# A change to a kernel

A Trainium2 kernel in Tile. Each change is traced through the code before it is run; then its result is given, and at the end why.

## The inputs

The reference program's inputs, by name, type and shape:

~~~text
x: float32 [4, 512, 512]
itok_BxS_13_99985: int32 [4, 512]
ctx_2048: float32 [4, 512, 512]
L0_ffn_norm_w: float32 [512]
L0_ffn_gate_w: float32 [32, 512]
L0_ffn_w13: float32 [32, 512, 512]
L0_ffn_w2: float32 [32, 256, 512]
L0_ffn_shared_gate_w: float32 [512, 256]
L0_ffn_shared_up_w: float32 [512, 256]
L0_ffn_shared_down_w: float32 [256, 512]
~~~

## The kernel

This version passes the check below. Parts that the changes do not touch are left out, as marked.

~~~python
import math
from contextlib import ExitStack, nullcontext
import concourse.bass as bass
import concourse.tile as tile
from concourse import mybir
from concourse._compat import with_exitstack
F32 = mybir.dt.float32
I32 = mybir.dt.int32
U32 = mybir.dt.uint32
AF = mybir.ActivationFunctionType
ALU = mybir.AluOpType
AX = mybir.AxisListType
PSUM = bass.MemoryType.PSUM
DRAM = bass.MemoryType.DRAM
P = 128
T = 2048
D = 512
DC = D // P
GT = 4
G = T // (GT * P)
EX = 4
NT = T // P
XB = NT + EX - 1
E = 32
K = 4
C = 512
CM = 256
MJ = CM // P
I = 256
IC = I // P
SQ = 32
NB = 4
XA, XWA = 6, 64
XZ, XWB = 18, 32
XPA, XPB = P // XWA, P // XWB
NXA = XA // XPA
NX = NXA + (XZ - XA) // XPB
LOW = ((26, 240), (29, 228))
SL = CM + XWA
NS = E * SL
RW = D + 2 * K + 1
FAR = 20000.0
PAD = NB * P
F16 = mybir.dt.float16
TOKENS_PER_EXPERT = 25000 // EX
LN_EPS = 1e-5
RMS_EPS = 1e-6
EXP_ZERO = -87.33654
# ... lines 49 to 64 left out
):
    nc = tc.nc
    const = ctx.enter_context(tc.tile_pool(name="const", bufs=1))
    dram = ctx.enter_context(tc.tile_pool(name="dram", bufs=1, space=DRAM))
    keep = ctx.enter_context(tc.tile_pool(name="keep", bufs=1))
    small = ctx.enter_context(tc.tile_pool(name="small", bufs=2))
    ps_t = ctx.enter_context(tc.tile_pool(name="ps_t", bufs=2, space=PSUM))
    ps_m = ctx.enter_context(tc.tile_pool(name="ps_m", bufs=3, space=PSUM))
    ps_o = ctx.enter_context(tc.tile_pool(name="ps_o", bufs=2, space=PSUM))
    ps_s = ctx.enter_context(tc.tile_pool(name="ps_s", bufs=1, space=PSUM))
    second = ctx.enter_context(ExitStack())
    mid = second.enter_context(tc.tile_pool(name="mid", bufs=2, side="right"))
    cols = second.enter_context(tc.tile_pool(name="cols", bufs=2, side="right"))
    first = ctx.enter_context(ExitStack())
    ctx_pool = first.enter_context(tc.tile_pool(name="ctx", bufs=1))
    xpool = first.enter_context(tc.tile_pool(name="xpool", bufs=2))
    h_dram = dram.tile([T, RW], F32, name="h_dram")
    s_dram = dram.tile([NS + T * K, RW], F32, name="s_dram")
    eo_last = dram.tile([E, D], F32, name="eo_last")
    tok_sb = const.tile([P, NT], I32, name="tok_sb")
    nc.sync.dma_start(tok_sb, tok)
    acc = keep.tile([P, NT, D], F32, name="acc")
    cT = ctx_pool.tile([P, EX, DC, D], F32, name="cT")
    def context(e):
        return nc.sync.dma_start(cT[:, e], ctxT[e].rearrange("(c p) f -> p c f", p=P))
    matrices = [context(e) for e in range(EX - 1)]
    gate_sb = const.tile([P, DC, E], F32, name="gate_sb")
    nw = const.tile([P, DC], F32, name="nw")
    nwq = const.tile([P, DC], F32, name="nwq")
    shw13 = keep.tile([P, DC, 2 * I], F32, name="shw13")
    shw2 = keep.tile([P, IC, D], F32, name="shw2")
    none = ctx_pool.tile([P, NB, RW], F32, name="none")
    def second_inputs(after_):
        for dst_, src in (
            (nw, norm_w),
            (nwq, norm_wq),
            (gate_sb, gateT.rearrange("(c p) e -> p c e", p=P)),
            (shw13[:, :, :I], sh_gate.rearrange("(c p) f -> p c f", p=P)),
            (shw13[:, :, I:], sh_up.rearrange("(c p) f -> p c f", p=P)),
            (shw2, sh_down.rearrange("(c p) d -> p c d", p=P)),
            (out[T:, :].rearrange("(p j) d -> p j d", j=NB), none[:, :, :D]),
        ):
            behind(nc.sync.dma_start(dst_, src), after_, mybir.DependencyClass.Sync)
    def const_iota(shape, pattern, name, base=0, channel=0):
        t = const.tile(shape, F32, name=name)
        nc.gpsimd.iota(t, pattern, base=base, channel_multiplier=channel, allow_small_or_imprecise_dtypes=True)
        return t
    iota_q = const_iota([P, P], [[1, P]], "iota_q")
    row_b = const_iota([P, XB], [[P, XB]], "row_b", channel=1)
    tok1 = const_iota([P, NT], [[1, NT]], "tok1", base=1, channel=NT)
    ones16 = const.tile([P, P], F16, name="ones16")
    nc.vector.memset(ones16, 1.0)
    tri16 = const.tile([P, P], F16, name="tri16")
    nc.vector.tensor_scalar(tri16, iota_q, row_b[:, 0:1], None, ALU.is_gt)
    iota16 = const.tile([P, P], F16, name="iota16")
    nc.vector.tensor_copy(iota16, iota_q)
    tok16 = const.tile([P, NT], F16, name="tok16")
    nc.vector.tensor_copy(tok16, tok1)
    ident = const.tile([P, P], F32, name="ident")
    at_hand = nc.vector.tensor_scalar(ident, iota_q, row_b[:, 0:1], None, ALU.is_equal)
    mhalf = const.tile([P, 2, GT], F32, name="mhalf")
    nc.vector.memset(mhalf, -0.5)
    early = const.tile([P, 1], F32, name="early")
    nc.scalar.activation(early, mhalf[:, 0, 0:1], AF.Silu)
    iota_e = const_iota([P, E], [[1, E]], "iota_e")
    spare = const_iota([P, NT, K], [[K * P, NT], [P, K]], "spare", base=NS, channel=1)
    nc.gpsimd.memset(none, 0.0)
    nc.gpsimd.iota(
        none[:, :, RW - 1 :], [[1, NB], [0, 1]], base=T, channel_multiplier=NB, allow_small_or_imprecise_dtypes=True
    )
    minus = const.tile([P, 2], F32, name="minus")
    nc.vector.memset(minus, -1.0)
    euler = const.tile([P, GT, K], F32, name="euler")
    nc.vector.memset(euler, math.e)
    def rank_rows(after_):
        rank_x = const_iota([P, NX], [[XPA, NX]], "rank_x")
        nc.gpsimd.iota(
            rank_x[:, NXA:], [[XPB, NX - NXA]], base=XA, channel_multiplier=0, allow_small_or_imprecise_dtypes=True
        )
        part = const.tile([P, 2], F32, name="part")
# ... lines 145 to 154 left out
    def split(s, pool, name, block=F32):
        shape = list(s.shape)
        si = pool.tile(shape, I32, tag="si" + name, name="si")
        nc.vector.tensor_copy(si, s)
        both = []
        for op, by, n, dtype in ((ALU.arith_shift_right, 7, "blk", block), (ALU.bitwise_and, P - 1, "row", F32)):
            vi = pool.tile(shape, I32, tag="vi" + n + name, name="vi")
            nc.vector.tensor_single_scalar(vi, si, by, op)
            v = pool.tile(shape, dtype, tag=n + name, name=f"{n}_{name}")
            nc.vector.tensor_copy(v, vi)
            both.append(v)
        return both
    def behind(ins, other, kind=mybir.DependencyClass.NoSync):
        tc.add_manual_dep(
            ins.ins,
            other.ins.name,
            mybir.DependencyInfo(kind, mybir.DependencyReason.DATA),
            reason="order",
        )
    def apart(ins, others, reason):
        for o in others:
            tc.declare_no_dep(ins.ins, o.ins, reason=reason)
    ge = ctx_pool.tile([P, EX + 1, NT], F16, name="ge")
# ... lines 178 to 183 left out
    xm = ctx_pool.tile([P, EX, NT], F16, name="xm")
# ... lines 185 to 187 left out
    pc_ = ps_s.tile([n, 1], F32, tag="sm", name="pc_")
    nc.tensor.matmul(pc_, xm_, ones16[:, 0:1], start=True, stop=True)
    cb = ctx_pool.tile([n, P], F16, name="cb")
    nc.vector.tensor_copy(cb, pc_.to_broadcast([n, P]))
    px = ps_o.tile([P, n], F32, tag="po", name="px")
    nc.tensor.matmul(px, tri16, xm_, start=True, stop=False)
    nc.tensor.matmul(px, cb, tri16[:n, :n], start=False, stop=True)
    pf = ps_m.tile([P, EX + 1], F32, tag="mm", name="pf")
    nc.tensor.matmul(pf, cb, tri16[:n, 0 : n + 1 : NT], start=True, stop=True)
    xv = ctx_pool.tile([P, EX, NT], F32, name="xv")
    nc.vector.tensor_tensor(xv, px.rearrange("p (e t) -> p e t", e=EX), xm, ALU.mult)
    xrow = const.tile([P, NT], F32, name="xrow")
    nc.vector.tensor_reduce(xrow, xv.rearrange("p e t -> p t e"), AX.X, ALU.add)
    xblk, xq = split(xrow, ctx_pool, "x", F16)
    xa = ctx_pool.tile([P, NT, P], F16, name="xa")
    xbt = ctx_pool.tile([P, NT, NT], F16, name="xbt")
    xb16 = ctx_pool.tile([P, NT, NT], F16, name="xb16")
    nc.vector.tensor_tensor(
        xbt,
        iota16[:, :NT].unsqueeze(1).to_broadcast([P, NT, NT]),
        xblk.unsqueeze(2).to_broadcast([P, NT, NT]),
        ALU.is_equal,
    )
    nc.vector.tensor_tensor(xb16, xbt, tok16.unsqueeze(2).to_broadcast([P, NT, NT]), ALU.mult)
    pi = ps_s.tile([P, NT], F32, tag="sm", name="pi")
    for i in range(NT):
        nc.vector.tensor_scalar(xa[:, i, :], iota16, xq[:, i : i + 1], None, ALU.is_equal)
        nc.tensor.matmul(pi, xa[:, i, :], xb16[:, i, :], start=(i == 0), stop=(i == NT - 1))
    xtok = const.tile([P, NT], I32, name="xtok")
    sorted_ = nc.vector.tensor_scalar(xtok, pi, -1.0, None, ALU.add)
    idle_ = ps_m.tile([P, GT * P], F32, tag="mm", name="idle_")
    def turn_over(n, after_):
        for q in range(n):
            ins = nc.tensor.matmul(
                idle_,
                xa[:, q, :],
                xa[:, 4 * (q % 4) : 4 * (q % 4) + 4, :].rearrange("p i t -> p (i t)"),
                start=True,
                stop=True,
            )
            behind(ins, after_, mybir.DependencyClass.Sync)
    turn_over(10, sorted_)
    fi = ctx_pool.tile([P, EX - 1], I32, name="fi")
    behind(nc.vector.tensor_scalar(fi, pf[:, 1:EX], float(T - 1), None, ALU.min), sorted_)
    nc.vector.tensor_single_scalar(fi, fi, 7, ALU.arith_shift_right)
    fe = ctx_pool.tile([P, EX - 1], F32, name="fe")
    nc.vector.tensor_tensor(fe, fi, iota_e[:, 1:EX], ALU.add)
    xb = ctx_pool.tile([P, XB, EX - 1], F32, name="xb")
    nc.vector.tensor_tensor(
        xb,
        iota_e[:, :XB].unsqueeze(2).to_broadcast([P, XB, EX - 1]),
        fe.unsqueeze(1).to_broadcast([P, XB, EX - 1]),
        ALU.is_ge,
    )
    be = ctx_pool.tile([P, XB], F32, name="be")
    nc.vector.tensor_reduce(be, xb, AX.X, ALU.add)
    be_i = ctx_pool.tile([P, XB], I32, name="be_i")
    nc.vector.tensor_copy(be_i, be)
    bl_i = ctx_pool.tile([P, XB], I32, name="bl_i")
    nc.vector.tensor_tensor(bl_i, iota_e[:, :XB], be, ALU.subtract)
    xs_ = ctx_pool.tile([P, EX + 1], F32, name="xs_")
    nc.vector.tensor_copy(xs_, pf)
    xw = ctx_pool.tile([P, XB], F32, name="xw")
    nc.vector.scalar_tensor_tensor(xw, be, -float(P), row_b, ALU.mult, ALU.add)
    valid = ctx_pool.tile([P, XB], F32, name="valid")
# ... lines 253 to 258 left out
    xmv = ctx_pool.tile([P, NT, 2], F32, name="xmv")
    xr = ctx_pool.tile([P, NT], F32, name="xr")
    loads, roots, powers, reads, adds_x, fronts = [], [], [], [], [], []
    on_pool = []
    def in_turn(ins):
        if on_pool:
            behind(ins, on_pool[-1])
        on_pool.append(ins)
    def x_block(j):
        ins = nc.gpsimd.indirect_dma_start(
            out=acc[:, j, :],
            out_offset=None,
            in_=x,
            in_offset=bass.IndirectOffsetOnAxis(ap=xtok[:, j : j + 1], axis=0),
        )
        apart(ins, reads + adds_x, "of blocks before")
        loads.append(ins)
        in_turn(ins)
    def x_moments(j):
        st = small.tile([P, nc.vector.BN_STATS_DIM], F32, tag="st", name=f"st_a{j}")
        ins = nc.vector.bn_stats(st, acc[:, j, :])
        nc.vector.bn_aggr(xmv[:, j, :], st)
        return ins
    def x_root(j, n=1):
        js = slice(j, j + n)
        ve = small.tile([P, GT], F32, tag="ve", name="ve")
        nc.vector.tensor_scalar(ve[:, :n], xmv[:, js, 1], LN_EPS, None, ALU.add)
        ins = nc.gpsimd.tensor_tensor(xr[:, js], ve[:, :n], mhalf[:, 0, :n], ALU.pow)
        apart(ins, powers, "of blocks before")
        roots.extend([ins] * n)
        in_turn(ins)
    def queued(after_):
        return tc.issue_after(after_.ins) if after_ is not None else nullcontext()
    downs, ups_, turned, turns, halves = [], [], [], [], []
    off = {}
    hn_, xT_, aT_, ups, made, held = {}, {}, {}, {}, {}, {}
    copies = []
    regs = {}
    def x_registers(b):
# ... lines 298 to 301 left out
        with queued(downs[-1] if downs else None):
            off[b] = nc.tensor.value_load(be_i[0:1, b : b + 1], min_val=0, max_val=min(b, EX - 1))
        with queued(adds_x[-1] if adds_x else halves[-1] if halves else None):
            dv = nc.vector.value_load(bl_i[0:1, b : b + 1], min_val=0, max_val=NT - 1)
# ... lines 306 to 310 left out
    def hold(b):
# ... lines 312 to 316 left out
        held[b] = ctx_pool.tile([P, DC, D], F32, tag="held", name=f"held{b}", bufs=2)
# ... lines 318 to 324 left out
    def x_norm(b):
# ... lines 326 to 328 left out
        rv = xpool.tile([P, 2], F32, tag="rv", name="rv", bufs=3)
# ... lines 330 to 335 left out
        hn_[b] = xpool.tile([P, D], F32, tag="hn", name="hn")
# ... lines 337 to 359 left out
    def turn_block(src, tag, name, eng, after_=None):
        t = xpool.tile([P, DC, P], F32, tag=tag, name=name)
        if eng is None:
            n, copies = DC // 2, []
            for h, copy in ((0, nc.scalar.copy), (n, nc.vector.tensor_copy)):
                tp = ps_t.tile([P, n, P], F32, tag="tp", name="tp")
# ... lines 366 to 371 left out
        tp = ps_t.tile([P, DC, P], F32, tag="tp", name="tp")
# ... lines 373 to 379 left out
    def up(b, fs, after_=None):
        if fs[0] == 0:
            ups[b] = ps_m.tile([P, DC, P], F32, tag="mm", name="pp")
# ... lines 383 to 395 left out
    def gate(b):
        s = xpool.tile([P, DC, P], F32, tag="s", name="s")
        nc.scalar.activation(s, ups[b], AF.Silu)
        aT_[b] = xpool.tile([P, DC, P], F32, tag="aT", name="aT")
        made[b] = nc.vector.tensor_tensor(aT_[b], s, ups[b], ALU.mult)
    def down(b):
        po = ps_o.tile([P, D], F32, tag="po", name="po")
# ... lines 403 to 422 left out
    def xattn():
        def fetched(*js):
            for j in js:
                x_block(j)
# ... lines 427 to 457 left out
        for b in range(XB):
            j = GT * (b // 2 + 1)
            if j < NT and b % 2 == 0:
                for i in range(j, j + GT):
                    st = x_moments(i)
                    if i == GT:
                        behind(st, made[0])
                x_root(j, GT)
                if j == GT:
# ... lines 467 to 469 left out
            if b + 3 < XB:
                x_norm(b + 3)
                if not b:
                    behind(powers[-1], made[0])
            if 0 < b < XB - 2:
                hold(b + 2)
# ... lines 476 to 498 left out
            for late_, what in ((3, spread), (4, number)):
                if j >= late_ and (j - late_) % GT == GT - 1:
                    if what is number:
                        count((j - late_) // GT)
                    what((j - late_) // GT)
    hs, h2T, tops = {}, {}, {}
    row_puts, out_puts, out_puts_l = [], [], []
    tails = []
    slot = const.tile([P, NT, K], I32, name="slot")
    before_ = [const.tile([P, E], F16, name=f"before{g}") for g in range(G + 1)]
    nc.vector.memset(before_[0], 0.0)
    mv2 = cols.tile([P, NT, 2], F32, name="mv2", bufs=1)
    rs = cols.tile([P, NT, 2], F32, name="rs", bufs=1)
    nb = cols.tile([P, NT, 2], F32, name="nb", bufs=1)
    r1 = cols.tile([P, NT], F32, name="r1", bufs=1)
    def settle(j):
        st = small.tile([P, nc.vector.BN_STATS_DIM], F32, tag="st", name=f"st_b{j}")
        nc.vector.bn_stats(st, acc[:, j, :])
        nc.vector.bn_aggr(mv2[:, j, :], st)
        v = mv2[:, j, 1:2]
        nc.vector.tensor_scalar(rs[:, j, 0:1], v, LN_EPS, None, ALU.add)
        nc.vector.scalar_tensor_tensor(rs[:, j, 1:2], rs[:, j, 0:1], RMS_EPS, v, ALU.mult, ALU.add)
        in_turn(nc.gpsimd.tensor_tensor(rs[:, j, :], rs[:, j, :], mhalf[:, 0, :2], ALU.pow))
    def norm(j):
        g, i = j // GT, j % GT
        if i == 0:
            hs[g] = cols.tile([P, GT, RW], F32, tag="h", name=f"h{g}", bufs=3)
        nc.vector.scalar_tensor_tensor(nb[:, j, :], rs[:, j, :], mv2[:, j, 0:1], minus, ALU.mult, ALU.mult)
        nc.vector.tensor_scalar(r1[:, j : j + 1], rs[:, j, 0:1], 1.0, None, ALU.add)
        for dst_, n, scale in ((hs[g][:, i, :D], 1, rs[:, j, 1:2]), (acc[:, j, :], 0, r1[:, j : j + 1])):
            ins = nc.scalar.activation(dst_, acc[:, j, :], AF.Identity, bias=nb[:, j, n : n + 1], scale=scale)
            apart(ins, adds_x[j + XB - NT + 1 :] + reads[j + XB - NT + 1 :], "of blocks that come later")
            fronts.append(ins)
    def turn_row(j, after_):
        g, i = j // GT, j % GT
        if i == 0:
            h2T[g] = cols.tile([P, DC, GT * P], F32, tag="h2T", name=f"h2T{g}", bufs=G)
        tp = ps_t.tile([P, DC, P], F32, tag="tp", name="tp")
        for c in range(DC):
            behind(nc.tensor.transpose(tp[:, c, :], hs[g][:, i, c * P : (c + 1) * P], ident), after_)
        rows = slice(i * P, (i + 1) * P)
        n = DC // 2
        nc.vector.tensor_tensor(
            h2T[g][:, :n, rows], tp[:, :n, :], nw[:, :n].unsqueeze(2).to_broadcast([P, n, P]), ALU.mult
        )
        for c in range(n, DC):
            nc.scalar.mul(h2T[g][:, c, rows], tp[:, c, :], nw[:, c : c + 1])
    def put_rows(table, index, src, puts, group):
        put = nc.gpsimd.indirect_dma_start(
            out=table,
            out_offset=bass.IndirectOffsetOnAxis(ap=index, axis=0),
            in_=src,
            in_offset=None,
        )
        if puts:
            tc.declare_no_dep(put.ins, group=group, reason="they write different rows")
        tc.add_to_no_dep_group(group, put.ins)
        puts.append(put)
        return put
    def route(g):
        pc = ps_t.tile([P, P], F32, tag="tp", name="pc")
        for c in range(DC):
            for i in range(GT):
                nc.tensor.matmul(
                    pc[i * E : (i + 1) * E, :],
                    gate_sb[:, c, :],
# ... lines 565 to 568 left out
        lT = tops[g] = mid.tile([P, P], F32, tag="lT", name=f"lT{g}")
        nc.scalar.copy(lT, pc)
    def choose(g, after_=None):
        lT = tops[g]
        pl = ps_s.tile([P, GT, E], F32, tag="sm", name="pl")
        ins = nc.tensor.transpose(pl.rearrange("p i e -> p (i e)"), lT, ident)
        if after_ is not None:
            behind(ins, after_)
        lg = mid.tile([P, GT, E], F32, tag="lg", name=f"lg{g}")
        nc.vector.tensor_copy(lg, pl)
        mx = mid.tile([P, GT], F32, tag="mx", name=f"mx{g}")
        nc.vector.tensor_reduce(mx, lg, AX.X, ALU.max)
        nc.vector.tensor_tensor(lg, lg, mx.unsqueeze(2).to_broadcast([P, GT, E]), ALU.subtract)
        nc.vector.tensor_scalar(lg, lg, EXP_ZERO, None, ALU.max)
        top = mid.tile([P, GT, 8], F32, tag="top", name=f"top{g}")
        idx = mid.tile([P, GT, 8], U32, tag="idx", name=f"idx{g}")
# ... lines 585 to 587 left out
        ex = mid.tile([P, GT, K], F32, tag="ex", name=f"ex{g}")
        if g < G - 1:
            nc.vector.memset(ex[:, :, 0:1], 1.0)
            nc.gpsimd.tensor_tensor(ex[:, :, 1:], euler[:, :, 1:], top[:, :, 1:K], ALU.pow)
        else:
            nc.scalar.activation(ex, top[:, :, 0:K], AF.Exp)
        tops[g] = idx, ex
    def spread(g):
        h = hs[g]
        idx, ex = tops[g]
        ef = h[:, :, D : D + K]
# ... lines 599 to 601 left out
        oh = mid.tile([P, GT, K, E], F32, tag="oh", name=f"oh{g}")
        nc.vector.tensor_tensor(
            oh,
            iota_e.unsqueeze(1).unsqueeze(1).to_broadcast([P, GT, K, E]),
            ef.unsqueeze(3).to_broadcast([P, GT, K, E]),
            ALU.is_equal,
        )
        mask = mid.tile([P, GT, E], F32, tag="mask", name=f"mask{g}")
# ... lines 610 to 612 left out
        own = mid.tile([P, E], F16, tag="own", name=f"own{g}")
# ... lines 614 to 616 left out
    def count(g):
        oh, mask, own, ex = tops[g]
        pn = ps_s.tile([P, E], F32, tag="sm", name="pn")
        for m, src, first_ in ((ones16, before_[g], True), (tri16, own, False)):
            behind(nc.tensor.matmul(pn, m, src, start=first_, stop=not first_), ups_[-1])
        tops[g] = oh, mask, pn, ex
    def number(g):
        oh, upto, pn, ex = tops[g]
        h = hs[g]
        ins = nc.vector.tensor_tensor(upto, upto, pn.unsqueeze(1).to_broadcast([P, GT, E]), ALU.add)
        if g < G - 1:
            behind(ins, adds_x[-1])
        nc.vector.tensor_tensor(oh, oh, upto.unsqueeze(2).to_broadcast([P, GT, K, E]), ALU.mult)
        at = mid.tile([P, GT, K], F32, tag="at", name=f"at{g}")
        nc.vector.tensor_reduce(at, oh, AX.X, ALU.add)
        has = mid.tile([P, GT, K], F32, tag="has", name=f"has{g}")
        nc.vector.tensor_scalar(has, at, float(SL), None, ALU.is_le)
        nc.vector.scalar_tensor_tensor(at, hs[g][:, :, D : D + K], float(SL), at, ALU.mult, ALU.add)
        js = slice(g * GT, (g + 1) * GT)
        nc.vector.scalar_tensor_tensor(at, at, -1.0, spare[:, js, :], ALU.add, ALU.subtract)
        nc.vector.tensor_tensor(at, at, has, ALU.mult)
        last_ = nc.vector.tensor_tensor(slot[:, js, :], at, spare[:, js, :], ALU.add)
        sm = mid.tile([P, GT], F32, tag="smx", name=f"smx{g}")
        behind(nc.vector.tensor_reduce(sm, ex, AX.X, ALU.add), last_)
        nc.vector.reciprocal(sm, sm)
        nc.vector.tensor_tensor(
            h[:, :, D + K : D + 2 * K], ex, sm.unsqueeze(2).to_broadcast([P, GT, K]), ALU.mult
        )
        behind(nc.vector.tensor_copy(h[:, :, RW - 1], xtok[:, g * GT : (g + 1) * GT]), last_)
        tails.append(
            lambda: nc.sync.dma_start(
                h_dram[g * GT * P : (g + 1) * GT * P, :].rearrange("(i p) w -> p i w", p=P), h
            )
        )
        if g != G - 2:
            while tails:
                tails.pop()()
    def scatter_one(j, k):
        g, i = j // GT, j % GT
        ins = put_rows(s_dram, slot[:, j, k : k + 1], hs[g][:, i, :], row_puts, "rows")
        behind(ins, on_pool[-1])
        return ins
    def scatter(j):
        for k in range(K):
            scatter_one(j, k)
    def base(j):
        return put_rows(out, xtok[:, j : j + 1], acc[:, j, :], out_puts, "base")
    to_put = []
    def step(product):
        if to_put:
            behind(to_put.pop(0)(), product, mybir.DependencyClass.Sync)
    def ranks():
        pn = ps_s.tile([P, E], F32, tag="sm", name="pn")
        nc.tensor.matmul(pn, ones16, before_[G], start=True, stop=True)
        n_e = slots.tile([P, E], F32, name="n_e")
        nc.vector.tensor_copy(n_e, pn)
        key = slots.tile([P, E], F32, name="key")
        nc.vector.scalar_tensor_tensor(key, n_e, float(E), iota_e, ALU.mult, ALU.subtract)
        grid = slots.tile([P, E, E], F32, tag="grid", name="grid")
        nc.vector.tensor_tensor(
            grid,
            key.unsqueeze(1).to_broadcast([P, E, E]),
            key.unsqueeze(2).to_broadcast([P, E, E]),
            ALU.is_gt,
        )
        rank = slots.tile([P, E], F32, name="rank")
        nc.vector.tensor_reduce(rank, grid, AX.X, ALU.add)
        def of(ranks_, n, name):
            pick = grid[:, :n, :]
            nc.vector.tensor_tensor(
                pick,
                ranks_.unsqueeze(2).to_broadcast([P, n, E]),
                rank.unsqueeze(1).to_broadcast([P, n, E]),
                ALU.is_equal,
            )
            nc.vector.tensor_tensor(pick, pick, iota_e.unsqueeze(1).to_broadcast([P, n, E]), ALU.mult)
            er = const.tile([P, n], F32, name=name)
            nc.vector.tensor_reduce(er, pick, AX.X, ALU.add)
            return er
        er = of(iota_e, E, "er")
        er_i = const.tile([P, E], I32, name="er_i")
        nc.vector.tensor_copy(er_i, er)
        er_x = of(rank_x, NX, "er_x")
        lim = slots.tile([P, E], F32, name="lim")
        more = slots.tile([P, E], F32, name="more")
# ... lines 702 to 710 left out
        over = slots.tile([P, 1], F32, name="over")
        nc.vector.tensor_reduce(over, lim, AX.X, ALU.add)
        over_i = const.tile([P, 1], I32, name="over_i")
        nc.vector.tensor_copy(over_i, over)
        return er, er_x, er_i, over_i
    HD = D // 2
    muls_s, adds_s = [], []
    def glu_up(xT, w13t, name):
        aT = cols.tile([P, IC, GT * P], F32, tag="aT", name=f"aT_{name}")
        for f in range(IC):
            pg = ps_m.tile([P, GT * P], F32, tag="mm", name="pg")
            pu = ps_m.tile([P, GT * P], F32, tag="mm", name="pu")
            for ps, fo in ((pg, f), (pu, IC + f)):
                for c in range(DC):
                    ins = nc.tensor.matmul(
                        ps, w13t[:, c, fo * P : (fo + 1) * P], xT[:, c, :], start=(c == 0), stop=(c == DC - 1)
                    )
# ... lines 728 to 731 left out
            s = mid.tile([P, GT * P], F32, tag="silu", name="s")
# ... lines 733 to 735 left out
    def glu_down(aT, w2t, i):
        po = ps_o.tile([P, D], F32, tag="po", name="po")
        for f in range(IC):
            ins = nc.tensor.matmul(
                po, aT[:, f, i * P : (i + 1) * P], w2t[:, f, :], start=(f == 0), stop=(f == IC - 1)
            )
        step(ins)
        return po
    def shared(g, aT):
        for i in range(GT):
            j = g * GT + i
            po = glu_down(aT, shw2, i)
            adds_s.append(nc.vector.tensor_tensor(acc[:, j, :], acc[:, j, :], po, ALU.add))
            to_put.append(lambda j=j: base(j))
    def blanks(after_):
        n = NS // (P * NB)
        ins = nc.sync.dma_start(
            s_dram[:NS, :].rearrange("(n p j) w -> p n (j w)", j=NB, p=P),
            none.rearrange("p j w -> p (j w)").unsqueeze(1).to_broadcast([P, n, NB * RW]),
        )
        behind(ins, after_, mybir.DependencyClass.Sync)
# ... lines 757 to 771 left out
    late = ctx.enter_context(tc.tile_pool(name="late", bufs=2))
    wts_a = ctx.enter_context(tc.tile_pool(name="wts_a", bufs=2))
    third = ctx.enter_context(ExitStack())
    slots = third.enter_context(tc.tile_pool(name="slots", bufs=1))
# ... lines 776 to 782 left out
    def weights(r, e=None):
# ... lines 784 to 786 left out
        a = wts.tile([P, DC, 2 * I], F32, tag="w13", name=f"w13_{r}")
        rows = w13[bass.ds(e, 1)].rearrange("o (p c) f -> p (o c) f", c=DC)
        for c in range(DC):
            load(a[:, c : c + 1], rows[:, c : c + 1])
        b = wts.tile([P, IC, D], F32, tag="w2", name=f"w2_{r}")
        rows = w2[bass.ds(e, 1)].rearrange("o (c p) d -> p (o c) d", p=P)
        for c in range(IC):
            load(b[:, c : c + 1], rows[:, c : c + 1])
        return a, b
    s_rows = s_dram[:NS, :].rearrange("(e s) w -> e s w", s=SL)
    on_sync = []
    def load(*args):
        on_sync.append(nc.sync.dma_start(*args))
    def expert(r):
        with queued(on_sync[-4] if len(on_sync) >= 4 else None):
            return nc.sync.value_load(er_i[0:1, r : r + 1], min_val=0, max_val=E - 1)
    def fetch_parts(z, rows):
        for q in range(P // SQ):
            load(
                z[q * SQ : (q + 1) * SQ, :, :],
                rows[:, :, q * P : (q + 1) * P].rearrange("o (r b) w -> b (o r) w", b=SQ),
            )
    def fetch(r):
        z = late.tile([P, CM // SQ, P], F32, tag="z", name=f"z_{r}", bufs=AHEAD + 1)
        of = late.tile([P, MJ, RW - D], F32, tag="of", name=f"of_{r}", bufs=AHEAD + 1)
        rows = s_rows[bass.ds(expert(r), 1), :CM, :]
        fetch_parts(z, rows)
        load(of, rows[:, :, D:].rearrange("o (j p) w -> p (o j) w", p=P))
        return z, of
    def fetch_x(rs_, name):
        m = P // len(rs_)
        z = late.tile([P, P // SQ, P], F32, tag="z_x", name=f"z_{name}", bufs=2)
        of = late.tile([P, 1, RW - D], F32, tag="of_x", name=f"of_{name}", bufs=2)
        num = late.tile([P, XPB], F32, tag="num_x", name=f"num_{name}", bufs=2)
        for i, r in enumerate(rs_):
            rows = s_rows[bass.ds(expert(r), 1), CM : CM + m, :]
            if m == SQ:
                load(z[:, i, :], rows[:, :, :D].rearrange("o s (q c) -> (o q) s c", c=P))
            else:
                fetch_parts(z[:, i * m // SQ : (i + 1) * m // SQ, :], rows)
            rows = rows.rearrange("o s w -> (o s) w")
            load(of[i * m : (i + 1) * m, 0, :], rows[:, D:])
            load(num[:m, i : i + 1], rows[:, RW - 1 :])
        return z, of, num
    def turn_parts(z, name, after_=None):
        n = z.shape[1] * SQ
        xT = late.tile([P, DC, n], F32, tag=f"xT{n}", name=f"xT_{name}", bufs=2)
        ins = nc.vector.transpose(
            xT.rearrange("p c (r b) -> p r c b", b=SQ), z.rearrange("p r (a c) -> p r c a", c=DC)
        )
        if after_ is not None:
            behind(ins, after_)
        h = 2 if n > P else DC
        ins = nc.vector.tensor_tensor(
            xT[:, :h, :], xT[:, :h, :], nwq[:, :h].unsqueeze(2).to_broadcast([P, h, n]), ALU.mult
        )
        for c in range(h, DC):
            nc.scalar.mul(xT[:, c, :], xT[:, c, :], nwq[:, c : c + 1])
        return xT, ins
    def tokens_of(num, to, last_):
        ins = nc.vector.tensor_copy(to, num)
        if last_ is not None:
            behind(ins, last_)
        return to
    def given(of, e, name, last_=None):
        n = of.shape[1]
        ws = last.tile([P, n, K], F32, tag=f"ws{n}", name=f"ws_{name}", bufs=2)
        ins = nc.vector.scalar_tensor_tensor(
            ws, of[:, :, :K], e, of[:, :, K : 2 * K], ALU.is_equal, ALU.mult
        )
        if last_ is not None:
            behind(ins, last_)
        wt = last.tile([P, n], F32, tag=f"wt{n}", name=f"wt_{name}", bufs=3)
        nc.vector.tensor_reduce(wt, ws, AX.X, ALU.add)
        return wt
    def turn(xg, name):
        xT = late.tile([P, DC, P], F32, tag=f"xT{P}", name=f"xT_{name}", bufs=2)
        tp = ps_t.tile([P, DC, P], F32, tag="tp", name="tp")
        for c in range(DC):
            nc.tensor.transpose(tp[:, c, :], xg[:, 0, c:D:DC], ident)
        nc.vector.tensor_tensor(xT, tp, nwq.unsqueeze(2).to_broadcast([P, DC, P]), ALU.mult)
        return xT
    adds = {}
    EO = 7
    def weighted(po, wt, name, tag, m=P):
        eo = last.tile([P, D], F32, tag=tag, name=f"eo_{name}", bufs=EO if tag == "eo" else 2)
        nc.scalar.mul(eo[:m, :], po[:m, :], wt[:m, :])
        return eo
    def push(eo, dst, group=None):
        put = nc.gpsimd.indirect_dma_start(
            out=out,
            out_offset=bass.IndirectOffsetOnAxis(ap=dst, axis=0),
# ... lines 879 to 884 left out
        if group is not None:
            if group in adds:
                tc.declare_no_dep(put.ins, group=group, reason="of one expert: other rows")
            tc.add_to_no_dep_group(group, put.ins)
            adds[group] = put
    def width(r):
        return min([CM] + [n for r_, n in LOW if r >= r_])
    def up_rank(xT, w13t, n, name, after_):
        pg = ps_m.tile([P, IC, CM], F32, tag="mm", name="pg")
        pu = [
            ps_m.tile([P, CM], F32, tag="mm", name="pu"),
            ps_t.tile([P, CM], F32, tag="tp", name="pu"),
        ]
        for ps, f in [(pg[:, f, :n], f) for f in range(IC)] + [(pu[f][:, :n], IC + f) for f in range(IC)]:
            for c in range(DC):
                last_up = nc.tensor.matmul(
                    ps, w13t[:, c, f * P : (f + 1) * P], xT[:, c, :n], start=(c == 0), stop=(c == DC - 1)
                )
        s = last.tile([P, IC, CM], F32, tag="silu", name="s", bufs=2)
        nc.scalar.activation(s[:, :, :n], pg[:, :, :n], AF.Silu)
        aT = last.tile([P, IC, CM], F32, tag="aTm", name=f"aT_{name}", bufs=2)
        for f in range(IC):
            ins = nc.vector.tensor_tensor(aT[:, f, :n], s[:, f, :n], pu[f][:, :n], ALU.mult)
            behind(ins, after_)
        if P < n < CM:
            nc.vector.memset(aT[:, :, n:], 0.0)
        return aT, ins, last_up
    def w2_sums(w2t, r):
        (b11, b12), (b21, b22) = [[w2t[:, f, j * HD : (j + 1) * HD] for j in range(2)] for f in range(IC)]
        t1, t2, t3, t4 = [last.tile([P, HD], F32, tag=f"t{i}", name=f"t{i}_r{r}") for i in range(1, 5)]
        for dst_, x_, y_ in ((t1, b12, b11), (t2, b22, t1), (t3, b22, b12), (t4, b21, t2)):
            nc.vector.tensor_tensor(dst_, x_, y_, ALU.subtract)
        return {1: b11, 2: b21, 3: b22, 4: t4, 5: t1, 6: t2, 7: t3}
    def down_rank_by_halves(aT, R, wt, to, r):
        (a11, a12), (a21, a22) = [[aT[:, f, i * P : (i + 1) * P] for f in range(IC)] for i in range(2)]
        s1, s2, s4 = [last.tile([P, P], F32, tag=f"s{i}", name=f"s{i}_r{r}") for i in (1, 2, 4)]
# ... lines 921 to 924 left out
        L = {1: a11, 2: a12, 3: s4, 4: a22, 5: s1, 6: s2, 7: a21}
        p12 = ps_o.tile([P, 2, HD], F32, tag="po", name="po")
        p5 = ps_o.tile([P, HD], F32, tag="po", name="po")
        eo = [last.tile([P, 2, HD], F32, tag="eo", name=f"eo_{r}_{j}", bufs=EO) for j in range(2)]
        def product(ps, i, first_):
            return nc.tensor.matmul(ps, L[i], R[i], start=first_, stop=True, skip_group_check=True)
        def put(i, j, ps):
            nc.scalar.mul(eo[i][:, j, :], ps, wt[:, i : i + 1])
        def add(i, j, ps):
            nc.vector.scalar_tensor_tensor(eo[i][:, j, :], ps, wt[:, i : i + 1], eo[i][:, j, :], ALU.mult, ALU.add)
# ... lines 935 to 952 left out
    def down_rank(aT, w2t, wt, to, n, r):
        for j in range(MJ):
            m = min(P, n - j * P)
            po = ps_o.tile([P, D], F32, tag="po", name="po")
            for f in range(IC):
                nc.tensor.matmul(
                    po[:m, :], aT[:, f, j * P : j * P + m], w2t[:, f, :], start=(f == 0), stop=(f == IC - 1)
                )
            eo = weighted(po, wt[:, j : j + 1], f"{r}_{j}", "eo", m)
            push(eo[:m, :], to[:m, j : j + 1], f"rank{r}")
    def up_block(xT, ws, name, after_=None):
        m = P // len(ws)
        pp = ps_m.tile([P, 2 * I], F32, tag="mm", name="pp_x")
        for c in range(DC):
            for i, (w13t, _) in reversed(list(enumerate(ws))):
                rr = slice(i * m, (i + 1) * m)
                ins = nc.tensor.matmul(pp[rr, :], xT[:, c, rr], w13t[:, c, :], start=(c == 0), stop=(c == DC - 1))
                if after_ is not None:
                    behind(ins, after_)
                after_ = ins
        s = last.tile([P, I], F32, tag="silu_x", name="s_x", bufs=1)
        nc.scalar.activation(s, pp[:, :I], AF.Silu)
        a = last.tile([P, I], F32, tag="a_x", name=f"a_{name}", bufs=1)
        nc.vector.tensor_tensor(a, s, pp[:, I:], ALU.mult)
        return a
    def turn_block_act(a, name):
        tp = ps_s.tile([P, IC, P], F32, tag="sm", name="tp_x")
        for f in range(IC):
            nc.tensor.transpose(tp[:, f, :], a[:, f * P : (f + 1) * P], ident)
        aT = last.tile([P, IC, P], F32, tag="aTx", name=f"aT_{name}", bufs=1)
        nc.vector.tensor_copy(aT, tp)
        return aT
    def down_block(aT, ws, after_=None):
        m = P // len(ws)
        po = ps_o.tile([P, D], F32, tag="po", name="po")
        for f in range(IC):
            for i, (_, w2t) in enumerate(ws):
                rr = slice(i * m, (i + 1) * m)
                ins = nc.tensor.matmul(po[rr, :], aT[:, f, rr], w2t[:, f, :], start=(f == 0), stop=(f == IC - 1))
                if after_ is not None:
                    behind(ins, after_)
                after_ = ins
        return po
    before = {}
# ... lines 997 to 1001 left out
        before[rs_[0]] = (n, rs_)
    def block_in(r):
        return fetch_x(before[r][1], f"x{before[r][0]}")
    def block_turned(r, rows, after_, first_=None):
        n, rs_ = before[r]
        z, of, num = rows
        xT, _ = turn_parts(z, f"x{n}", first_)
        w = given(of, er_x[:, n : n + 1], f"x{n}", after_)
        m, k = P // len(rs_), len(rs_)
        return xT, w, tokens_of(num[:m, :k], to_x[:m, n, :k], after_)
    def block_up(r, turned_, after_):
        n, rs_ = before[r]
        xT, w, to = turned_
        ws = [wt[q] for q in rs_]
        return n, rs_, ws, up_block(xT, ws, f"x{n}", after_), w, to
    AHEAD, WAHEAD = 3, 5
    wt = [weights(0), weights(1)]
    got = {0: fetch(0)}
    rows_x = {0: block_in(0)}
    got[1] = fetch(1)
    third.close()
    second.close()
    wts_b = ctx.enter_context(tc.tile_pool(name="wts_b", bufs=4))
    last = ctx.enter_context(tc.tile_pool(name="last", bufs=1))
    to_all = last.tile([P, E, MJ], I32, name="to_all")
    to_x = last.tile([P, NX, XPB], I32, name="to_x")
    part = {}
    for r in range(2, AHEAD):
        got[r] = fetch(r)
        if r in before:
            rows_x[r] = block_in(r)
# ... lines 1033 to 1036 left out
    turned_x = block_turned(0, rows_x.pop(0), None, muls_s[-1])
    xT, next_ = turn_parts(got[0][0], "0", adds_s[-GT])
    for r in range(E):
        if r + AHEAD < E:
            got[r + AHEAD] = fetch(r + AHEAD)
        if r + AHEAD in before:
            rows_x[r + AHEAD] = block_in(r + AHEAD)
        for q in ahead[r]:
            if q < E:
# ... lines 1046 to 1048 left out
        if r + 1 < E:
            xT_next, next_ = turn_parts(got[r + 1][0], f"{r + 1}")
        R = w2_sums(wt[r][1], r) if r < E - 1 else None
        aT, made, last_up = up_rank(xT, wt[r][0], width(r), f"r{r}", next_)
        pend = block_up(r, turned_x, last_up) if r in before else None
        wr = given(got[r][1], er[:, r : r + 1], f"{r}", made)
        to = tokens_of(got[r][1][:, :, RW - D - 1], to_all[:, r, :], made)
        if r + 1 in before:
            turned_x = block_turned(r + 1, rows_x.pop(r + 1), made)
        if R is not None:
            last_up = down_rank_by_halves(aT, R, wr, to, r)
        else:
            down_rank(aT, wt[r][1], wr, to, width(r), r)
        if pend:
            n, rs_, ws, a, xw, tox = pend
# ... lines 1064 to 1072 left out
    slots = ctx.enter_context(tc.tile_pool(name="slots_l", bufs=1))
    with tc.If(need > 0):
        for j in range(NT):
            put_rows(out, xtok[:, j : j + 1], acc[:, j, :], out_puts_l, "base again")
        xrow_i = slots.tile([P, NT], I32, name="xrow_i")
        nc.vector.tensor_copy(xrow_i, xrow)
        ids = slots.tile([P, NT, K], F32, name="ids")
        lost = slots.tile([P, NT, K], F32, name="lost")
        upto = slots.tile([P, NT, E], F32, name="upto")
        def masked(q):
            oh = slots.tile([P, GT, K, E], F32, tag="oh", name=f"oh_l{q}", bufs=2)
            nc.vector.tensor_tensor(
                oh,
                iota_e.unsqueeze(1).unsqueeze(1).to_broadcast([P, GT, K, E]),
                ids[:, q * GT : (q + 1) * GT, :].unsqueeze(3).to_broadcast([P, GT, K, E]),
                ALU.is_equal,
            )
            return oh
        def gathered(table, index, width, tag, name):
            pool = late if tag == "xg_x" else last
            rows = pool.tile([P, 1, width], F32, tag=tag, name=name, bufs=2 if tag == "xg_x" else EO)
            nc.gpsimd.indirect_dma_start(
                out=rows[:, 0, :],
                out_offset=None,
                in_=table,
                in_offset=bass.IndirectOffsetOnAxis(ap=index, axis=0),
            )
            return rows
        for t in range(NT):
            rows = gathered(h_dram, xrow_i[:, t : t + 1], RW, "xg_x", f"h_l{t}")
            nc.vector.tensor_copy(ids[:, t, :], rows[:, 0, D : D + K])
            nc.vector.tensor_copy(lost[:, t, :], rows[:, 0, D + K : D + 2 * K])
        for q in range(NT // GT):
            nc.vector.tensor_reduce(
# ... lines 1107 to 1110 left out
        tri = slots.tile([P, P], F32, name="tri")
        nc.vector.tensor_copy(tri, tri16)
        pn = ps_s.tile([P, E], F32, tag="sm", name="pn_l")
        nc.tensor.matmul(pn, tri, upto[:, NT - 1, :], start=True, stop=True)
        nc.vector.tensor_tensor(upto, upto, pn.unsqueeze(1).to_broadcast([P, NT, E]), ALU.add)
        at = slots.tile([P, NT, K], F32, name="at_l")
        for q in range(NT // GT):
            oh, js = masked(q), slice(q * GT, (q + 1) * GT)
            nc.vector.tensor_tensor(oh, oh, upto[:, js, :].unsqueeze(2).to_broadcast([P, GT, K, E]), ALU.mult)
            nc.vector.tensor_reduce(at[:, js, :], oh, AX.X, ALU.add)
        past = slots.tile([P, NT, K], F32, name="past")
# ... lines 1122 to 1128 left out
        iota_b = slots.tile([P, n], F32, name="iota_b")
        nc.gpsimd.iota(iota_b, [[1, n]], base=0, channel_multiplier=0, allow_small_or_imprecise_dtypes=True)
        tok1 = slots.tile([P, NT], F32, name="tok1_l")
        nc.gpsimd.iota(tok1, [[1, NT]], base=1, channel_multiplier=NT, allow_small_or_imprecise_dtypes=True)
        xrow1 = slots.tile([P, NT], F32, name="xrow1")
        nc.vector.tensor_scalar(xrow1, xrow, 1.0, None, ALU.add)
        nums = []
        for which, val in (("row", xrow1), ("tok", tok1)):
            pt = ps_s.tile([P, n], F32, tag="sm", name="pt")
            for t in range(NT):
                a = slots.tile([P, K, P], F16, tag="a_one", name="a_one")
                b = slots.tile([P, K, n], F16, tag="b_one", name="b_one")
# ... lines 1141 to 1149 left out
            num = slots.tile([P, n], F32, name=f"num_{which}")
            nc.vector.tensor_copy(num, pt)
            nums.append(num)
        src = slots.tile([P, n], I32, name="src_l")
        nc.vector.tensor_scalar(src, nums[0], -1.0, 0.0, ALU.add, ALU.max)
        pad = slots.tile([P, n], F32, name="pad_l")
        nc.vector.tensor_scalar(pad, nums[1], 0.0, None, ALU.is_equal)
        pad_row = slots.tile([P, 1], F32, name="pad_row")
        nc.vector.tensor_scalar(pad_row, row_b[:, 0:1], float(T + 1), None, ALU.add)
        nc.vector.scalar_tensor_tensor(pad, pad, pad_row, nums[1], ALU.mult, ALU.add)
        dst = slots.tile([P, n], I32, name="dst_l")
        nc.vector.tensor_scalar(dst, pad, -1.0, None, ALU.add)
        NL = C // P
        for e in range(E):
            w = weights(e, e)
            for b in range(e * NL, (e + 1) * NL):
# ... lines 1166 to 1169 left out
                if b % NL == NL - 1:
                    tail = last.tile([P, D], F32, tag="eo", name=f"last{e}", bufs=EO)
# ... lines 1172 to 1174 left out
        ids_i = slots.tile([P, NT, K], I32, name="ids_i")
        nc.vector.tensor_copy(ids_i, ids)
        out_i = out[:T, :].rearrange("(p i) d -> p i d", i=NT)
        for t in range(NT):
            o = last.tile([P, D], F32, tag="eo", name=f"o{t}", bufs=EO)
# ... lines 1180 to 1184 left out
def kernel(**inputs):
# ... lines 1186 to 1188 left out
    def given(name):
        return np.asarray(inputs[name])
# ... lines 1191 to 1207 left out
    args = [
        nc.dram_tensor(n, a.shape, mybir.dt.from_np(a.dtype), kind="ExternalInput").ap() for n, a in arrays.items()
    ]
    out = nc.dram_tensor("out", (T + PAD, D), F32, kind="ExternalOutput").ap()
# ... lines 1212 to 1216 left out
~~~

## The check

Each version is built for the chip and then run in the instruction-level simulator with its race detector on. The run must end, and the outputs must be finite and agree with the reference within bounds. A version can fail by a data race, a semaphore race, a deadlock, NaN or inf, wrong values, a read of memory that it has not written, or a refusal by the build. The simulator fills memory that was never written with NaN and refuses most reads of bytes that still belong to an earlier tile. Tile gives a tile its slot at its first write; tiles of one tag take their slots in the order in which the code first writes them, while other ready work may be reordered; a deadlock over slots is found when the kernel is built. The race detector takes semaphore waits and drains, with what follows from them, as order. Queue order serves between TensorE's matmuls and transposes, except in the row-tile case below; on another engine it does not order a compute instruction's write after an earlier compute instruction's read, whatever the distance. It also counts as data races, when nothing orders them, two engines on one PSUM bank and 32-partition quadrant, reads included; two matmuls from different row tiles of one tiling mode into one bank and quadrant; and two Pool instructions in which different Q7 cores both read or both write the same 16 partitions, the cores being counted from each operand's start partition. A wait on an engine's compute instruction covers its earlier compute instructions. Most reads of SBUF or PSUM bytes last written under another tensor's name are refused, padding included.

## Change 1, to the kernel above

~~~diff
--- before.py
+++ after.py
@@ -38,7 +38,8 @@
 LOW = ((26, 240), (29, 228))
 SL = CM + XWA
 NS = E * SL
-RW = D + 2 * K + 1
+RU = D + 2 * K + 1
+RW = -(-RU // 64) * 64
 FAR = 20000.0
 PAD = NB * P
 F16 = mybir.dt.float16
@@ -130,7 +131,7 @@
     spare = const_iota([P, NT, K], [[K * P, NT], [P, K]], "spare", base=NS, channel=1)
     nc.gpsimd.memset(none, 0.0)
     nc.gpsimd.iota(
-        none[:, :, RW - 1 :], [[1, NB], [0, 1]], base=T, channel_multiplier=NB, allow_small_or_imprecise_dtypes=True
+        none[:, :, RU - 1 : RU], [[1, NB], [0, 1]], base=T, channel_multiplier=NB, allow_small_or_imprecise_dtypes=True
     )
     minus = const.tile([P, 2], F32, name="minus")
     nc.vector.memset(minus, -1.0)
@@ -201,18 +202,17 @@
     xblk, xq = split(xrow, ctx_pool, "x", F16)
     xa = ctx_pool.tile([P, NT, P], F16, name="xa")
     xbt = ctx_pool.tile([P, NT, NT], F16, name="xbt")
-    xb16 = ctx_pool.tile([P, NT, NT], F16, name="xb16")
     nc.vector.tensor_tensor(
         xbt,
         iota16[:, :NT].unsqueeze(1).to_broadcast([P, NT, NT]),
         xblk.unsqueeze(2).to_broadcast([P, NT, NT]),
         ALU.is_equal,
     )
-    nc.vector.tensor_tensor(xb16, xbt, tok16.unsqueeze(2).to_broadcast([P, NT, NT]), ALU.mult)
+    nc.vector.tensor_tensor(xbt, xbt, tok16.unsqueeze(2).to_broadcast([P, NT, NT]), ALU.mult)
     pi = ps_s.tile([P, NT], F32, tag="sm", name="pi")
     for i in range(NT):
         nc.vector.tensor_scalar(xa[:, i, :], iota16, xq[:, i : i + 1], None, ALU.is_equal)
-        nc.tensor.matmul(pi, xa[:, i, :], xb16[:, i, :], start=(i == 0), stop=(i == NT - 1))
+        nc.tensor.matmul(pi, xa[:, i, :], xbt[:, i, :], start=(i == 0), stop=(i == NT - 1))
     xtok = const.tile([P, NT], I32, name="xtok")
     sorted_ = nc.vector.tensor_scalar(xtok, pi, -1.0, None, ALU.add)
     idle_ = ps_m.tile([P, GT * P], F32, tag="mm", name="idle_")
@@ -642,7 +642,7 @@
         nc.vector.tensor_tensor(
             h[:, :, D + K : D + 2 * K], ex, sm.unsqueeze(2).to_broadcast([P, GT, K]), ALU.mult
         )
-        behind(nc.vector.tensor_copy(h[:, :, RW - 1], xtok[:, g * GT : (g + 1) * GT]), last_)
+        behind(nc.vector.tensor_copy(h[:, :, RU - 1], xtok[:, g * GT : (g + 1) * GT]), last_)
         tails.append(
             lambda: nc.sync.dma_start(
                 h_dram[g * GT * P : (g + 1) * GT * P, :].rearrange("(i p) w -> p i w", p=P), h
@@ -808,15 +808,15 @@
             )
     def fetch(r):
         z = late.tile([P, CM // SQ, P], F32, tag="z", name=f"z_{r}", bufs=AHEAD + 1)
-        of = late.tile([P, MJ, RW - D], F32, tag="of", name=f"of_{r}", bufs=AHEAD + 1)
+        of = late.tile([P, MJ, RU - D], F32, tag="of", name=f"of_{r}", bufs=AHEAD + 1)
         rows = s_rows[bass.ds(expert(r), 1), :CM, :]
         fetch_parts(z, rows)
-        load(of, rows[:, :, D:].rearrange("o (j p) w -> p (o j) w", p=P))
+        load(of, rows[:, :, D:RU].rearrange("o (j p) w -> p (o j) w", p=P))
         return z, of
     def fetch_x(rs_, name):
         m = P // len(rs_)
         z = late.tile([P, P // SQ, P], F32, tag="z_x", name=f"z_{name}", bufs=2)
-        of = late.tile([P, 1, RW - D], F32, tag="of_x", name=f"of_{name}", bufs=2)
+        of = late.tile([P, 1, RU - D], F32, tag="of_x", name=f"of_{name}", bufs=2)
         num = late.tile([P, XPB], F32, tag="num_x", name=f"num_{name}", bufs=2)
         for i, r in enumerate(rs_):
             rows = s_rows[bass.ds(expert(r), 1), CM : CM + m, :]
@@ -825,8 +825,8 @@
             else:
                 fetch_parts(z[:, i * m // SQ : (i + 1) * m // SQ, :], rows)
             rows = rows.rearrange("o s w -> (o s) w")
-            load(of[i * m : (i + 1) * m, 0, :], rows[:, D:])
-            load(num[:m, i : i + 1], rows[:, RW - 1 :])
+            load(of[i * m : (i + 1) * m, 0, :], rows[:, D:RU])
+            load(num[:m, i : i + 1], rows[:, RU - 1 : RU])
         return z, of, num
     def turn_parts(z, name, after_=None):
         n = z.shape[1] * SQ
@@ -1052,7 +1052,7 @@
         aT, made, last_up = up_rank(xT, wt[r][0], width(r), f"r{r}", next_)
         pend = block_up(r, turned_x, last_up) if r in before else None
         wr = given(got[r][1], er[:, r : r + 1], f"{r}", made)
-        to = tokens_of(got[r][1][:, :, RW - D - 1], to_all[:, r, :], made)
+        to = tokens_of(got[r][1][:, :, RU - D - 1], to_all[:, r, :], made)
         if r + 1 in before:
             turned_x = block_turned(r + 1, rows_x.pop(r + 1), made)
         if R is not None:
~~~

### Trace

1. The hunks, in order.
- Constants: `RU = D + 2*K + 1` = 521 is new. `RW` becomes -(-521 // 64) * 64 = 9 * 64 = 576. This widens `h_dram`, `s_dram`, `none`, `hs[g]` (tag "h") and the late `gathered(..., RW, "xg_x", ...)` tile.
- The iota into `none` now targets column 520 as `RU - 1 : RU`.
- `xb16` is removed. The multiply by `tok16` runs in place on `xbt`, and the matmuls into `pi` read `xbt`.
- `number`: the token copy goes to `h[:, :, RU - 1]`, column 520.
- `fetch`: `of` is [128, 2, 9] and is loaded from columns `D:RU`.
- `fetch_x`: `of` is [128, 1, 9], loaded from `D:RU`; `num` is loaded from `RU - 1 : RU`.
- Main loop: `tokens_of` reads `of[:, :, RU - D - 1]`, index 8.

2. `none`. Who writes the 55 new columns, 521 to 575? `nc.gpsimd.memset(none, 0.0)` covers the whole [128, 4, 576] tile. The iota then overwrites column 520 with T + 4p + j, the column it wrote when RW was 521. `blanks` reads `none.rearrange("p j w -> p (j w)")` with `NB * RW` = 2304 elements per partition, all written. Its destination `s_dram[:NS, :]` has NS = 32 * 320 = 10240 rows, n = 10240 / 512 = 20, and each row is 576 wide on both sides. The padding store reads `none[:, :, :D]` only. Every byte read here has a writer.

3. `xbt` in place. The first `tensor_tensor` writes all of `xbt` [128, 16, 16] with 0 or 1. The second reads `xbt` and writes the same elements at the same addresses. It is a read after write on one tile and one engine, and Tile tracks it from the tile's access history and places the wait. Input and output coincide exactly, so no element is read after another position has overwritten it. Both SBUF inputs start at partition 0. Values are `tok16`, 1 to 2048, exact in fp16. The matmuls for i = 0, 8 and 15 read `xbt[:, i, :]`, which the multiply wrote last, so each is ordered behind it. Printed lines show no other reader of the unmultiplied `xbt`. This hunk holds the values it held before.

4. Space. Per partition, `none` grows from 4 * 521 * 4 = 8336, padded to 8352, to 4 * 576 * 4 = 9216 bytes, +864. Tag "h" has `bufs=3`, each slot growing by the same 864, +2592. `xb16` frees 16 * 16 * 2 = 512. The net growth in the first phase is about 2944 bytes. Tag "xg_x" grows by 2 * 192 = 384 bytes in the later phase, its slots being padded to 32 bytes. The total is not formed here. A refusal for space stays possible and is not shown.

5. The tile `hs[g]`. It is allocated in `norm`: `hs[g] = cols.tile([P, GT, RW], F32, tag="h", ...)`, now [128, 4, 576]. The writers by column range:
- 0 to 511: the activation in `norm` into `hs[g][:, i, :D]`.
- 512 to 515: `ef = h[:, :, D : D + K]` in `spread`. The lines after it are left out; the printed view is four columns wide.
- 516 to 519: `h[:, :, D + K : D + 2 * K]` in `number`.
- 520: `tensor_copy(h[:, :, RU - 1], xtok[...])` in `number`.

With RW = 521 these four ranges filled the row exactly. Now columns 521 to 575 remain, 55 floats or 220 bytes per row. No column range over them could exist before the change, and the diff adds no memset or copy into them. The unchanged left-out lines were written for a 521-wide row, and the diff moves the one printed `RW - 1` writer to `RU - 1`. No printed line writes `h[:, :, 521:576]`.

6. The readers of `hs[g]`. The transposes in `turn_row` read `hs[g][:, i, c * P : (c + 1) * P]` for c = 0 to 3, columns 0 to 511, all written. Two readers take the whole row and are not narrowed by the diff:
- `scatter_one`: `put_rows(s_dram, slot[:, j, k : k + 1], hs[g][:, i, :], row_puts, "rows")`. The source is [128, 576].
- the tail in `number`: `nc.sync.dma_start(h_dram[...].rearrange("(i p) w -> p i w", p=P), h)`. The source is the full [128, 4, 576].

For g = 0, `if g != G - 2` is 0 != 2, so the tail is emitted at once and reads all of `h0`. For g = 2 it is held, and g = 3 emits both. Does the read for g = 0 touch unwritten bytes? In each partition it reads bytes 2084 to 2303 of each of four 2304-byte rows, and nothing has written them under the name `h0`. `scatter_one(0, 0)` reads the same bytes of row i = 0. This happens on every schedule, since no instruction covers the range.

7. What those bytes hold. For g = 0, 1 and 2 the three slots of "h" are taken for the first time. Their padding is either never written, and so NaN-filled, or left from an earlier tile. For g = 3 the slot comes from an earlier `h` whose padding was equally unwritten. The check lists a read of unwritten memory as a failure, and refuses most reads of bytes last written under another name, padding included. The first whole-row DMA of group 0 is such a read.

8. Would NaN reach an output if the read were let through? The padding would land in `s_dram` and `h_dram` columns 521 to 575. `fetch_parts` reads `q * P : (q + 1) * P` for q = 0 to 3, columns 0 to 511. The `m == SQ` load reads `:D`. `of` reads 512 to 520 and `num` reads 520. The late `gathered` loads 576 columns, but the printed copies use `D : D + K` and `D + K : D + 2 * K`, and `turn` uses `c:D:DC`. The padding therefore enters no printed arithmetic, so the fault is the read itself and not a NaN in `out`.

9. The remaining hunks. `of` stays 9 wide, as `RW - D` was. `given` reads `of[:, :, :K]` and `K : 2 * K`; `tokens_of` reads index 8, column 520 of the row, which holds the token number from `number` or the pad row from `none`. Shapes match: [128, 2, 9] in `fetch`; [64, 9] or [32, 9] and [m, 1] in `fetch_x`. The indirect puts address `s_dram` by row on axis 0, with source and table both 576 wide. No wait, PSUM tile or `apart` call is added or removed beyond the in-place dependency of step 3.

10. Weighing. A space refusal would come first, at build, but the growth is about 3 KiB and no printed sum shows an overflow. The read of `h[:, :, 521:576]` is certain on every schedule, at the `h_dram` store or the first scatter of group 0. The forecast is a failure by a read of memory never written under that tile.

Verdict before the run: it reads memory that it has not written, or goes out of bounds (chance of passing: 17 in 100).

### Result

The version read memory that it had not written, or went out of bounds.

~~~text
RuntimeError: Attempt to read data for sbuf tensor h0_934 (id: 128) accessed memory that's partially uninitialized
~~~

## Trying a fix

Steps 5 to 7 found this: `h0_934` in the message is `h0`, whose columns 521 to 575 lack a writer while group 0's whole-row DMAs read them. A write of `h[:, :, RU:]` in `number`, ahead of both kinds of reader, supplies the bytes and keeps the 576-wide rows.

~~~diff
--- before.py
+++ after.py
@@ -643,4 +643,5 @@
             h[:, :, D + K : D + 2 * K], ex, sm.unsqueeze(2).to_broadcast([P, GT, K]), ALU.mult
         )
+        nc.vector.memset(h[:, :, RU:], 0.0)
         behind(nc.vector.tensor_copy(h[:, :, RU - 1], xtok[:, g * GT : (g + 1) * GT]), last_)
         tails.append(
~~~

The memset covers all 55 padding columns of the four rows in each group, and Tile orders the store and the scatters after it as real reads. `none` is already full. No tile is added, and the failing version got past the build, so space should hold. The memset joins existing Vector writes to a tile that has its slot. What remains is a fault in later lines that the early stop hid, or a scheduling change. Chance of passing: 85 in 100.

The patched version passed the check.

The run confirms that writing `h[:, :, RU:]` in `number` removes the refusal and that the build still fits; the patched version was not run on a chip. The patch cures the unwritten read and keeps the 576-wide rows, at the price of one more Vector write per group. The zeros enter no printed arithmetic. By the printed code the same write could stand where `norm` creates `hs[g]`. The in-place `xbt` hunk was not tested alone.

## Why change 1 failed

The rule comes from the check: in most reads of SBUF or PSUM, a whole-row DMA's among them, every byte read needs a writer under that tile, whether or not its value is used later.

In the original kernel the whole-row DMAs were safe because the writes in `norm`, `spread` and `number` filled all 521 columns of `hs[g]`.

By the printed code only the checker objects: stale padding would be copied into DRAM scratch and, where the late block runs, by `gathered(h_dram, ..., RW, "xg_x", ...)` back into SBUF, where no printed line uses it. Some late uses of `gathered` rows are left out, and a chip was not run.

The trace in hindsight. The forecast was right. Steps 5 and 6 decided it, and both hold. Step 5 rested on the left-out body of `spread` not writing past column 520, which the message bears out. Step 8 rested partly on left-out lines of the late block.

The result settles step 4's doubt: the build found space. It supports step 7 that the refusal falls on `h0`, worded as uninitialized memory. It leaves open which DMA came first. The patched version keeps the in-place `xbt` multiply, which agrees with step 3 in the simulator. The trace named no second fault, and the run of the patched version showed none.

To carry over. When a row-width constant is padded, list every tile shaped by it and compare the columns written with the columns that any instruction reads, whole-row DMAs above all. A tile cleared whole, like `none`, is covered; a tile filled range by range, like `hs[g]`, leaves the new columns unwritten.
